# A change to a kernel

A Trainium2 kernel in Tile for eight cores. Each change is traced through the code before it is run; then its result is given, and at the end why.

## The inputs

From the reference program:

~~~python
kernel_name = 'mk_flamingo_gated_d1_seqx_r8_07eef5'
~~~

The reference program's inputs, by name, type and shape, before any split over the cores:

~~~text
x: bfloat16 [4, 256, 256]
ctx_512: bfloat16 [4, 1601, 64]
g_xattn: bfloat16 [1]
g_ffn: bfloat16 [1]
L0_xattn_Wq: bfloat16 [2048, 256]
L0_xattn_w_kc_q: bfloat16 [16, 128, 192]
L0_xattn_w_kc_kv: bfloat16 [16, 128, 64]
L0_xattn_W_qr: bfloat16 [16, 192, 64]
L0_xattn_W_kr: bfloat16 [16, 64, 64]
L0_xattn_Wo: bfloat16 [256, 2048]
L0_ffn_w1: bfloat16 [1024, 256]
L0_ffn_g1: bfloat16 [256]
L0_ffn_w2: bfloat16 [1024, 256]
L0_ffn_g2: bfloat16 [256]
L0_ffn_w3: bfloat16 [256, 1024]
L0_ffn_g3: bfloat16 [1024]
~~~

## The kernel

This version passes the check below.

~~~python
import math
import ml_dtypes
import numpy as np
import concourse.bass as bass
import concourse.tile as tile
from concourse import mybir
from concourse.masks import make_identity
F = mybir.dt.float32
B = mybir.dt.bfloat16
H16 = mybir.dt.float16
ACT = mybir.ActivationFunctionType
OP = mybir.AluOpType
X = mybir.AxisListType.X
ALL = ("core_a", "core_b", "hbm")
MAGIC = 1536.0
NT = 13
R = 124
L = 1601
C0 = 4
C1 = 9
def input_shard_spec():
    return {
        "x": (("core_a", "core_b"), "hbm", None),
        "ctx_512": (("core_a", "core_b"), None, None),
        "L0_xattn_Wq": (ALL, None),
        "L0_xattn_w_kc_q": (ALL, None, None),
        "L0_xattn_w_kc_kv": (ALL, None, None),
        "L0_xattn_W_qr": (ALL, None, None),
        "L0_xattn_W_kr": (ALL, None, None),
        "L0_xattn_Wo": (None, ALL),
        "L0_ffn_w1": (ALL, None),
        "L0_ffn_w2": (ALL, None),
        "L0_ffn_w3": (None, ALL),
    }
def _rows():
    p, t = np.meshgrid(np.arange(R), np.arange(NT), indexing="ij")
    return np.where(p < R - 1, NT * p + t, L - NT + t)
def _rope_table():
    inv = (1.0 / 10000.0 ** (np.arange(0, 64, 2, dtype=np.float32) / 64)).astype(np.float32)
    f = np.arange(L, dtype=np.float32)[:, None] * inv[None, :]
    sin = np.repeat(np.sin(f), 2, axis=-1)
    cos = np.repeat(np.cos(f), 2, axis=-1)
    sin[:, :32] = -sin[:, :32]
    tab = np.stack([cos, sin], axis=1)[_rows()]
    return np.ascontiguousarray(tab).astype(ml_dtypes.bfloat16)
def kernel(tc, ins, outs):
    nc = tc.nc
    groups = [list(range(8))]
    x_in = ins["x"][0, :, :]
    ctx_in = ins["ctx_512"][0, :, :]
    rope_d = nc.inline_tensor(_rope_table(), name="rope_c")
    with tc.sbuf_pool(name="sb", bufs=1) as sb, tc.sbuf_pool(name="pp", bufs=3) as ppool, tc.psum_pool(
        name="ps", bufs=1
    ) as ps:
        def s_tile(dtype=F):
            return ps.tile([128, 1024] if dtype == F else [128, 2048], dtype, tag="s", bufs=2, name="s")
        def b_tile(tag, dtype=F):
            return ps.tile([128, 512] if dtype == F else [128, 1024], dtype, tag=tag, name=tag)
        def flat(ap):
            names = "abcd"[: len(ap.shape) - 1]
            return ap.rearrange("p %s -> p (%s)" % (" ".join(names), " ".join(names)))
        order = tc.manual_schedule(
            engines={
                mybir.EngineType.PE,
                mybir.EngineType.DVE,
                mybir.EngineType.Activation,
                mybir.EngineType.Pool,
                mybir.EngineType.SP,
            }
        )
        order.__enter__()
        dz = sb.tile([128, 512], B, name="dz")
        nc.vector.memset(dz[:], 0.0)
        warm_t = [None]
        def warm_bank(tag):
            warm_t[0] = s_tile() if tag == "s" else b_tile(tag)
        def warm(n, cols, rhs=None):
            for _ in range(n):
                nc.tensor.matmul(
                    warm_t[0][:, 0:cols], dz[:, 0:128], dz[:, 0:cols] if rhs is None else rhs,
                    start=True, stop=True, skip_group_check=True,
                )
        warm_bank("avC")
        warm(5, 512)
        wq = sb.tile([128, 2, 256], B, name="wq")
        kcq = sb.tile([128, 2, 192], B, name="kcq")
        wqr = sb.tile([96, 2, 2, 64], B, name="wqr")
        wkr = sb.tile([128, 64], B, name="wkr")
        xt = sb.tile([128, 256], B, name="xt")
        kv = sb.tile([R, NT, 64], B, name="kv")
        rope = sb.tile([R, NT, 2, 64], B, name="rope")
        gx = sb.tile([128, 2], B, name="gx")
        g12 = sb.tile([128, 2, 256], B, name="g12")
        g3 = sb.tile([128, 1024], B, name="g3")
        kckv = sb.tile([128, 2, 64], B, name="kckv")
        wo = sb.tile([128, 2, 256], B, name="wo")
        wf = sb.tile([128, 3, 256], B, name="wf")
        ident = sb.tile([128, 128], B, name="ident")
        nc.sync.dma_start(out=wq[:], in_=ins["L0_xattn_Wq"][:, :].rearrange("(p s) d -> p s d", s=2))
        nc.scalar.dma_start(
            out=kcq[:],
            in_=ins["L0_xattn_w_kc_q"][:, :, :].rearrange("h k q -> (h k) q").rearrange("(p s) q -> p s q", s=2),
        )
        nc.gpsimd.dma_start(
            out=kv[R - 1 : R, :, :], in_=ctx_in[L - NT : L, :].rearrange("(p t) d -> p t d", p=1)
        )
        nc.sync.dma_start(out=xt[:], in_=x_in)
        nc.scalar.dma_start(out=wqr[:], in_=ins["L0_xattn_W_qr"][:, :, :].rearrange("h (p c) r -> p h c r", c=2))
        nc.gpsimd.dma_start(out=wkr[:], in_=ins["L0_xattn_W_kr"][:, :, :].rearrange("h d r -> (h d) r"))
        kv_src = ctx_in[0 : NT * (R - 1), :].rearrange("(p t) d -> p t d", t=NT)
        nc.sync.dma_start(out=kv[0 : R - 1, 0:C0, :], in_=kv_src[:, 0:C0, :])
        nc.scalar.preload_act_table_set("natural_log_exp_and_others")
        nc.sync.dma_start(out=rope[:, 0:C0], in_=rope_d[:, 0:C0, :, :])
        nc.sync.dma_start(out=kv[0 : R - 1, C0:NT, :], in_=kv_src[:, C0:NT, :])
        nc.sync.dma_start(out=rope[:, C0:NT], in_=rope_d[:, C0:NT, :, :])
        nc.sync.dma_start(out=wo[:], in_=ins["L0_xattn_Wo"][:, :].rearrange("(c p) k -> p c k", c=2))
        nc.sync.dma_start(out=kckv[:], in_=ins["L0_xattn_w_kc_kv"][:, :, :].rearrange("h k d -> k h d"))
        nc.sync.dma_start(out=wf[:, 0, :], in_=ins["L0_ffn_w1"][:, :])
        nc.sync.dma_start(out=wf[:, 1, :], in_=ins["L0_ffn_w2"][:, :])
        nc.sync.dma_start(
            out=wf[:, 2, :].rearrange("p (c k) -> p c k", c=2),
            in_=ins["L0_ffn_w3"][:, :].rearrange("(c p) k -> p c k", c=2),
        )
        nc.sync.dma_start(out=gx[:, 0:1], in_=ins["g_xattn"][:].partition_broadcast(128))
        nc.sync.dma_start(out=gx[:, 1:2], in_=ins["g_ffn"][:].partition_broadcast(128))
        for j, nm in enumerate(("L0_ffn_g1", "L0_ffn_g2")):
            nc.sync.dma_start(out=g12[:, j, :], in_=ins[nm][:].partition_broadcast(128))
        nc.sync.dma_start(out=g3[:], in_=ins["L0_ffn_g3"][:].partition_broadcast(128))
        make_identity(nc, ident[:])
        cst = sb.tile([128, 4], F, name="cst")
        for i, v in enumerate((1e-5, 1e-13, 0.5, -0.5)):
            nc.gpsimd.memset(cst[:, i : i + 1], v)
        magic = sb.tile([128, 1], F, name="magic")
        nc.gpsimd.memset(magic[:], MAGIC)
        lnk = sb.tile([128, 1], F, name="lnk")
        nc.gpsimd.memset(lnk[:], math.log(1.27e6))
        nmagic = sb.tile([128, 1], F, name="nmagic")
        nc.gpsimd.memset(nmagic[:], -MAGIC)
        kva = sb.tile([R, NT, 66], B, name="kva")
        nc.gpsimd.memset(kva[:, :, 64:66], 1.0)
        ones = sb.tile([128, 128], F, name="ones")
        nc.gpsimd.memset(ones[:], 1.0 / 262144.0)
        identh = sb.tile([128, 128], H16, name="identh")
        aown = sb.tile([128, 2, 128], B, name="aown")
        aev = sb.tile([128, 8, 2, 128], B, name="aev")
        bown = sb.tile([128, 1024], B, name="bown")
        bev = sb.tile([128, 8, 1024], B, name="bev")
        wabs = sb.tile([128, 3], F, name="wabs")
        sev = sb.tile([128, 8, 3], F, name="sev")
        wsend = sb.tile([128, 768], B, name="wsend")
        wev = sb.tile([128, 8, 768], B, name="wev")
        pid_v = nc.vector.partition_id()
        pid_g = nc.gpsimd.partition_id()
        coll = tc.collective(replica_groups=groups, shared_outs=[aev[:], sev[:], bev[:], wev[:]], sems=4)
        cc = coll.__enter__()
        sa, ss, sbb, sw = cc.sems
        st1 = sb.tile([128, 6], F, name="st1")
        mv1 = sb.tile([128, 2], F, name="mv1")
        rs1 = sb.tile([128, 2], F, name="rs1")
        xn = sb.tile([128, 256], B, name="xn")
        xnT = sb.tile([128, 2, 128], B, name="xnT")
        t1 = sb.tile([R, NT, 64], B, name="t1")
        t2 = sb.tile([R, NT, 64], B, name="t2")
        kvT = sb.tile([128, NT, 128], B, name="kvT")
        qT = sb.tile([128, 8, 128], B, name="qT")
        c1 = sb.tile([96, 2, 2, 256], B, name="c1")
        wT = sb.tile([128, 320], B, name="wT")
        m1 = sb.tile([96, 2, 128], B, name="m1")
        def rope_sin(t0, t1_):
            ts = slice(t0, t1_)
            nc.gpsimd.tensor_tensor(t2[:, ts, 0:32], kv[:, ts, 32:64], rope[:, ts, 1, 0:32], op=OP.mult)
            nc.gpsimd.tensor_tensor(t2[:, ts, 32:64], kv[:, ts, 0:32], rope[:, ts, 1, 32:64], op=OP.mult)
        def rope_cos(t0, t1_):
            ts = slice(t0, t1_)
            nc.vector.tensor_tensor(t1[:, ts, :], kv[:, ts, :], rope[:, ts, 0, :], op=OP.mult)
        def rope_add(t0, t1_):
            ts = slice(t0, t1_)
            nc.vector.tensor_tensor(kva[:, ts, 0:64], t1[:, ts, :], t2[:, ts, :], op=OP.add)
        def kvt_mm(t0, t1_, tag):
            kp = b_tile(tag, B)
            for t in range(t0, t1_):
                for j in range(2):
                    nc.tensor.transpose(
                        kp[64 * j : 64 * (j + 1), 128 * (t - t0) : 128 * (t - t0) + R], kva[:, t, 0:64], ident[0:R, 0:R]
                    )
            return kp[:, 0 : 128 * (t1_ - t0)].rearrange("p (t c) -> p t c", c=128)[:, :, 0:R]
        c1p = [b_tile("avA"), b_tile("avB")]
        for c in range(2):
            for s in range(2):
                for h in range(2):
                    nc.tensor.matmul(
                        c1p[h][0:96, 256 * c : 256 * (c + 1)],
                        kcq[64 * h : 64 * (h + 1), s, c::2],
                        wq[64 * h : 64 * (h + 1), s, :],
                        start=(s == 0),
                        stop=(s == 1),
                    )
        nc.vector.bn_stats(st1[:], xt[:])
        nc.vector.bn_aggr(mv1[:], st1[:])
        nc.scalar.activation(rs1[:, 0:1], mv1[:, 1:2], ACT.Ln, bias=cst[:, 0:1])
        nc.vector.tensor_copy(flat(c1[:, 1]), c1p[1][0:96, :])
        nc.scalar.copy(flat(c1[:, 0]), c1p[0][0:96, :])
        nc.scalar.activation(rs1[:, 1:2], rs1[:, 0:1], ACT.Exp, scale=-0.5)
        rope_sin(0, C0)
        wtp0 = b_tile("m", B)
        for h in range(2):
            nc.tensor.transpose(
                wtp0[:, 128 + 96 * h : 128 + 96 * (h + 1)],
                wqr[:, h, :, :].rearrange("p c r -> p (c r)"),
                ident[0:96, 0:96],
            )
        nc.tensor.transpose(wtp0[0:64, 0:128], wkr[:], ident[:])
        nc.tensor.transpose(wtp0[64:128, 0:128], wkr[:], ident[:])
        nc.vector.tensor_copy(wT[:], wtp0[:, 0:320])
        rope_cos(0, C0)
        warm(2, 256)
        m1p, m1q = s_tile(), s_tile()
        for h in range(2):
            for c, mp in ((0, m1p), (1, m1q)):
                nc.tensor.matmul(
                    mp[0:96, 64 * h : 64 * (h + 1)],
                    wT[64 * c : 64 * (c + 1), 128 + 96 * h : 128 + 96 * (h + 1)],
                    wT[64 * c : 64 * (c + 1), 64 * h : 64 * (h + 1)],
                    start=True,
                    stop=True,
                )
        nc.scalar.copy(m1[:, 1, :], m1q[0:96, 0:128])
        nc.vector.tensor_copy(m1[:, 0, :], m1p[0:96, 0:128])
        nc.vector.tensor_scalar(xn[:], xt[:], mv1[:, 0:1], rs1[:, 1:2], op0=OP.subtract, op1=OP.mult)
        rope_add(0, C0)
        warm(1, 256)
        ap_ = b_tile("avA")
        for h in range(2):
            for dc in range(2):
                for c in range(2):
                    nc.tensor.matmul(
                        ap_[:, 128 * dc + 64 * h : 128 * dc + 64 * (h + 1)],
                        c1[:, h, c, 128 * dc : 128 * (dc + 1)],
                        m1[:, c, 64 * h : 64 * (h + 1)],
                        start=(c == 0),
                        stop=(c == 1),
                    )
        xtp = b_tile("m", B)
        for c in range(2):
            nc.tensor.transpose(xtp[:, 128 * c : 128 * (c + 1)], xn[:, 128 * c : 128 * (c + 1)], ident[:])
        nc.scalar.copy(flat(xnT[:]), xtp[:, 0:256])
        nc.vector.tensor_copy(flat(aown[:]), ap_[:, 0:256])
        rope_cos(C0, C1)
        rope_sin(C0, C1)
        gt = sb.tile([128, 2], F, name="gt")
        gate = sb.tile([128, 2], F, name="gate")
        cc.remote_dma_broadcast_einops(
            aev[:].rearrange("p r c d -> p r (c d)"), flat(aown[:]), remote_sem=sa, repeat="R p f -> S p R f"
        )
        rope_sin(C1, NT)
        warm(2, 256)
        nc.scalar.copy(kvT[:, 0:C0, 0:R], kvt_mm(0, C0, "avB"))
        nc.gpsimd.tensor_scalar(gt[:], gx[:], 40.0, None, op0=OP.min)
        nc.scalar.activation(gt[:], gt[:], ACT.Exp, scale=2.0)
        nc.gpsimd.tensor_scalar(gt[:], gt[:], 1.0, None, op0=OP.add)
        warm(2, 256)
        qop = b_tile("m")
        for c in range(2):
            nc.tensor.matmul(qop[:, 0:128], aown[:, c, :], xnT[:, c, :], start=(c == 0), stop=(c == 1))
        rope_add(C0, C1)
        nc.vector.tensor_copy(qT[:, 0, :], qop[:, 0:128])
        warm(2, 512)
        kvt1 = kvt_mm(C0, C1, "avC")
        rope_cos(C1, NT)
        nc.gpsimd.tensor_copy(identh[:], ident[:])
        items = [(0, t) for t in range(NT)]
        items += [(j, t) for t in range(NT) for j in (1, 2)]
        items += [(j, t) for t in range(NT) for j in (3, 4)]
        items += [(j, t) for t in range(NT) for j in (5, 6)] + [(7, t) for t in range(NT)]
        units = [items[4 * u : 4 * u + 4] for u in range(len(items) // 4)]
        s_of, p_of = {}, {}
        ctxn = sb.tile([128, 16, 64], B, name="ctxn")
        rden = sb.tile([128, 16], F, name="rden")
        ctxT = sb.tile([128, 8, 128], B, name="ctxT")
        first_of_bank = set()
        banks = {}
        def scores(u):
            st = s_of[u] = s_tile()
            it = units[u]
            i = 0
            while i < 4:
                n = 1
                while i + n < 4 and it[i + n] == (it[i][0] + n, it[i][1]):
                    n += 1
                j, t = it[i]
                for par in range(2):
                    nc.tensor.matmul(
                        st[0:R, 512 * par + 128 * i : 512 * par + 128 * (i + n)],
                        kvT[64 * par : 64 * (par + 1), t, 0:R],
                        qT[64 * par : 64 * (par + 1), j : j + n, :],
                        start=True,
                        stop=True,
                    )
                i += n
        def exps(u):
            p = p_of[u] = ppool.tile([R, 2, 4, 128], B, name="p")
            nc.scalar.activation(flat(p[:]), s_of.pop(u)[0:R, :], ACT.Exp)
        def where(j):
            if j < 3:
                return "avA", 2 * j
            if j < 5:
                return "avB", 2 * (j - 3)
            return "avA2", 2 * (j - 5)
        def av(u):
            p = p_of.pop(u)
            for i, (j, t) in enumerate(units[u]):
                rows = R if t >= NT - 2 else R - 1
                key, o = where(j)
                fresh = key not in banks
                if fresh:
                    banks[key] = b_tile(key[0:3])
                for par in range(2):
                    nc.tensor.matmul(
                        banks[key][:, 65 * (o + par) : 65 * (o + par + 1)],
                        p[0:rows, par, i, :],
                        kva[0:rows, t, 0:65],
                        start=fresh and par == 0,
                        stop=t == NT - 1,
                        skip_group_check=True,
                    )
        def normalise(j0, n):
            key, o = where(j0)
            a3 = banks[key][:, 65 * o : 65 * (o + 2 * n)].rearrange("p (j d) -> p j d", d=65)
            hs = slice(2 * j0, 2 * (j0 + n))
            nc.vector.reciprocal(rden[:, hs].unsqueeze(2), a3[:, :, 64:65])
            nc.vector.tensor_tensor(
                ctxn[:, hs, :], a3[:, :, 0:64], rden[:, hs].unsqueeze(2).to_broadcast([128, 2 * n, 64]), op=OP.mult
            )
        def ctx_t(j0, n):
            cp = b_tile("m", B)
            for i in range(n):
                j = j0 + i
                nc.tensor.transpose(cp[:, 128 * i : 128 * (i + 1)], flat(ctxn[:, 2 * j : 2 * j + 2, :]), ident[:])
            nc.vector.tensor_copy(flat(ctxT[:, j0 : j0 + n, :]), cp[:, 0 : 128 * n])
        def b_of(j):
            return bown[:, :] if j == 0 else bev[:, j - 1, :]
        scores(0)
        exps(0)
        nc.vector.tensor_copy(kvT[:, C0:C1, 0:R], kvt1)
        rope_add(C1, NT)
        scores(1)
        kvt2 = kvt_mm(C1, NT, "avB")
        cc.wait_inc(sa, 16, acquire=[aev[:]])
        nc.vector.tensor_copy(aev[:, bass.ds(pid_v, 1), :, :], aev[:, 7:8, :, :])
        nc.vector.tensor_copy(kvT[:, C1:NT, 0:R], kvt2)
        def q_of(tag, j0, n):
            qp = b_tile(tag)
            for i in range(n):
                for c in range(2):
                    nc.tensor.matmul(
                        qp[:, 128 * i : 128 * (i + 1)], aev[:, j0 - 1 + i, c, :], xnT[:, c, :], start=(c == 0), stop=(c == 1)
                    )
            nc.vector.tensor_copy(flat(qT[:, j0 : j0 + n, :]), qp[:, 0 : 128 * n])
        q_of("m", 1, 2)
        ath = sb.tile([128, 3], F, name="ath")
        woT = sb.tile([128, 2, 256], B, name="woT")
        b32 = sb.tile([128, 256], F, name="b32")
        bs = sb.tile([128, 1], F, name="bs")
        def out_weights_a():
            wop = b_tile("m", B)
            for h in range(2):
                for c in range(2):
                    nc.tensor.transpose(
                        wop[:, (2 * h + c) * 128 : (2 * h + c + 1) * 128], wo[:, c, 128 * h : 128 * (h + 1)], ident[:]
                    )
            nc.vector.tensor_copy(flat(woT[:]), wop[:, 0:512])
        def gates():
            nc.vector.reciprocal(gt[:], gt[:])
            nc.gpsimd.tensor_scalar(gate[:], gt[:], -2.0, 1.0, op0=OP.mult, op1=OP.add)
        def out_weights_b():
            bp = b_tile("m")
            for h in range(2):
                nc.tensor.matmul(bp[64 * h : 64 * (h + 1), 0:256], kckv[:, h, :], woT[:, h, :], start=True, stop=True)
            nc.vector.tensor_scalar(
                b32[:], bp[:, 0:256], gate[:, 0:1], None, op0=OP.mult, op1=OP.add, accum_out=bs[:]
            )
            nc.gpsimd.tensor_copy(bown[:, 768:1024], b32[:])
            nc.vector.tensor_scalar(bs[:], bs[:], 1.0 / 256.0, None, op0=OP.mult)
            for j in range(2):
                nc.vector.scalar_tensor_tensor(
                    bown[:, 256 * j : 256 * (j + 1)], b32[:], bs[:], g12[:, j, :], op0=OP.subtract, op1=OP.mult
                )
            nc.vector.tensor_scalar(bown[:, 512:768], b32[:], bs[:], None, op0=OP.subtract)
            cc.remote_dma_broadcast_einops(bev[:], bown[:], remote_sem=sbb, repeat="R p f -> S p R f")
        smean = sb.tile([128, 3], F, name="smean")
        def weight_means():
            for j in range(3):
                nc.vector.tensor_reduce(
                    wabs[:, j : j + 1], wf[:, j, :], axis=X, op=OP.add, apply_absolute_value=True
                )
            cc.remote_dma_broadcast_einops(sev[:], wabs[:], remote_sem=ss, repeat="R p f -> S p R f")
        def ternary():
            cc.wait_inc(ss, 16, acquire=[sev[:]])
            ssum = sb.tile([128, 3], F, name="ssum")
            nc.vector.tensor_reduce(ssum[:], sev[:].rearrange("p r j -> p j r"), axis=X, op=OP.add)
            sp = b_tile("m")
            nc.tensor.matmul(sp[:, 0:3], ones[:], ssum[:], start=True, stop=True)
            nc.vector.tensor_copy(smean[:], sp[:, 0:3])
        th = sb.tile([128, 2, 3], F, name="th")
        lt = sb.tile([128, 3, 256], B, name="lt")
        tern = sb.tile([128, 3, 256], B, name="tern")
        def ternary_b():
            k_th = math.atanh(0.5)
            nc.vector.tensor_scalar(th[:, 1, :], smean[:], 1e-8, -k_th, op0=OP.add, op1=OP.mult)
            nc.vector.tensor_scalar(th[:, 0, :], smean[:], 1e-8, k_th, op0=OP.add, op1=OP.mult)
            for j in range(3):
                nc.vector.tensor_scalar(lt[:, j, :], wf[:, j, :], th[:, 1, j : j + 1], None, op0=OP.is_lt)
                nc.vector.scalar_tensor_tensor(
                    tern[:, j, :], wf[:, j, :], th[:, 0, j : j + 1], lt[:, j, :], op0=OP.is_gt, op1=OP.subtract
                )
        def ternary_c():
            wtp = b_tile("m", B)
            for j in range(3):
                for c in range(2):
                    nc.tensor.transpose(
                        wtp[:, (2 * j + c) * 128 : (2 * j + c + 1) * 128], tern[:, j, 128 * c : 128 * (c + 1)], ident[:]
                    )
            nc.vector.tensor_copy(wsend[:], wtp[:, 0:768])
            cc.remote_dma_broadcast_einops(wev[:], wsend[:], remote_sem=sw, repeat="R p f -> S p R f")
        def dequant():
            an = sb.tile([128, 3], F, name="an")
            ad = sb.tile([128, 3], F, name="ad")
            nc.gpsimd.tensor_scalar(ad[:], smean[:], -1.0, 1.0, op0=OP.mult, op1=OP.add)
            nc.vector.reciprocal(ad[:], ad[:])
            nc.gpsimd.tensor_scalar(an[:], smean[:], 1.0, None, op0=OP.add)
            nc.gpsimd.tensor_tensor(an[:], an[:], ad[:], op=OP.mult)
            nc.scalar.activation(ath[:], an[:], ACT.Ln)
            nc.gpsimd.tensor_scalar(ath[:], ath[:], 0.5, None, op0=OP.mult)
            nc.gpsimd.tensor_tensor(ath[:, 2:3], ath[:, 2:3], gate[:, 1:2], op=OP.mult)
        xhi = sb.tile([128, 4, 256], B, name="xhi")
        xlo = sb.tile([128, 3, 256], B, name="xlo")
        xf = sb.tile([128, 3, 256], F, name="xf")
        def residual():
            nc.vector.tensor_scalar(xf[:, 2, :], xt[:], mv1[:, 0:1], None, op0=OP.subtract)
            for j in range(2):
                nc.gpsimd.tensor_tensor(xf[:, j, :], xf[:, 2, :], g12[:, j, :], op=OP.mult)
            nc.gpsimd.tensor_copy(xhi[:, 0:3, :], xf[:])
            nc.gpsimd.tensor_copy(xhi[:, 3, :], xt[:])
        def residual_low():
            nc.gpsimd.tensor_tensor(xlo[:], xf[:], xhi[:, 0:3, :], op=OP.subtract)
        def o_start(part, o):
            if part == 2:
                nc.tensor.matmul(o[:, 256:512], ident[:], xhi[:, 3, :], start=False, stop=False, skip_group_check=True)
                return
            v = slice(0, 2) if part == 0 else slice(2, 3)
            n = 512 if part == 0 else 256
            nc.tensor.matmul(o[:, 0:n], ident[:], flat(xhi[:, v, :]), start=True, stop=False, skip_group_check=True)
        def o_low(part):
            v = slice(0, 2) if part == 0 else slice(2, 3)
            n = 512 if part == 0 else 256
            nc.tensor.matmul(
                o12[part][:, 0:n], ident[:], flat(xlo[:, v, :]), start=False, stop=False, skip_group_check=True
            )
        def o_add(part, o, j):
            a, b = ((0, 512), (512, 768), (768, 1024))[part]
            nc.tensor.matmul(
                o[:, 256:512] if part == 2 else o[:, 0 : b - a], ctxT[:, j, :], b_of(j)[:, a:b],
                start=False, stop=(j == 7), skip_group_check=True,
            )
        def b_arrived():
            cc.wait_inc(sbb, 16, acquire=[bev[:]])
            nc.gpsimd.tensor_copy(bev[:, bass.ds(nc.gpsimd.partition_id(), 1), :], bev[:, 7:8, :])
        o12 = [None, None]
        def begin_o(part, tag):
            o12[part] = b_tile(tag)
            o_start(part, o12[part])
        def add(*pj):
            return [lambda p=p, j=j: o_add(p, o12[p], j) for p, j in pj]
        todo = {
            0: [gates, residual, weight_means],
            1: [out_weights_a],
            3: [out_weights_b, residual_low],
            5: [lambda: q_of("avC", 3, 3)],
            6: [lambda: q_of("avB", 6, 2)],
            8: [ternary],
            9: [lambda: normalise(0, 3), ternary_b],
            11: [lambda: ctx_t(0, 3), b_arrived],
            12: [lambda: begin_o(0, "avC")],
            13: [lambda: o_low(0)],
            14: [ternary_c],
            15: add((0, 0)) + [dequant],
            16: add((0, 1)) + [lambda: normalise(3, 2)],
            17: add((0, 2)),
            18: [lambda: ctx_t(3, 2), lambda: begin_o(1, "avB"), lambda: o_low(1)],
            19: add((0, 3), (1, 0)),
            20: add((0, 4), (1, 1)),
            21: add((1, 2), (1, 3)),
            22: add((1, 4)) + [lambda: normalise(5, 2)],
            23: [lambda: ctx_t(5, 2)],
            24: add((0, 5), (0, 6), (1, 5), (1, 6)),
        }
        nu = len(units)
        for u in range(nu):
            if u + 1 < nu:
                exps(u + 1)
            if u + 2 < nu:
                scores(u + 2)
            if u < nu - 1:
                av(u)
            for f in todo.get(u, ()):
                f()
        av(nu - 1)
        warm_bank("s")
        normalise(7, 1)
        warm(2, 512)
        ctx_t(7, 1)
        o_add(1, o12[1], 7)
        o_add(0, o12[0], 7)
        cc.wait_inc(sw, 16, acquire=[wev[:]])
        coll.__exit__(None, None, None)
        o1, o2 = o12
        sqj = sb.tile([128, 256], B, name="sqj")
        vs = sb.tile([128, 4], F, name="vs")
        nc.scalar.activation(sqj[:], o2[:, 0:256], ACT.Square, accum_out=vs[:, 0:1])
        nc.scalar.activation(vs[:, 1:2], vs[:, 0:1], ACT.Ln, scale=(1.0 + 1e-8) / 256.0, bias=cst[:, 1:2])
        nc.scalar.activation(vs[:, 2:3], vs[:, 1:2], ACT.Exp, scale=-0.5, bias=lnk[:])
        am = sb.tile([128, 2], F, name="am")
        ra = sb.tile([128, 2], F, name="ra")
        sc = sb.tile([128, 2], F, name="sc")
        rr = sb.tile([128, 2], F, name="rr")
        for j in range(2):
            nc.vector.tensor_reduce(
                am[:, j : j + 1], o1[:, 256 * j : 256 * (j + 1)], axis=X, op=OP.max, apply_absolute_value=True
            )
        for j in range(2):
            nc.vector.reciprocal(ra[:, j : j + 1], am[:, j : j + 1])
        for j in range(2):
            nc.vector.tensor_scalar(sc[:, j : j + 1], ra[:, j : j + 1], 127.0, vs[:, 2:3], op0=OP.mult, op1=OP.min)
        o_start(2, o2)
        for j in range(8):
            o_add(2, o2, j)
        nc.scalar.preload_act_table_set("silu_and_others")
        qh = sb.tile([128, 2, 256], H16, name="qh")
        qqT = sb.tile([128, 4, 128], B, name="qqT")
        nc.vector.tensor_scalar(qh[:, 0, :], o1[:, 0:256], sc[:, 0:1], MAGIC, op0=OP.mult, op1=OP.add)
        nc.vector.tensor_scalar(qh[:, 1, :], o1[:, 256:512], sc[:, 1:2], MAGIC, op0=OP.mult, op1=OP.add)
        warm(1, 256)
        for j, tag in ((0, "m"), (1, "avA")):
            qtp = b_tile(tag, H16)
            for c in range(2):
                nc.tensor.transpose(
                    qtp[:, c * 128 : (c + 1) * 128], qh[:, j, 128 * c : 128 * (c + 1)], identh[:]
                )
            if j == 0:
                nc.vector.tensor_scalar(flat(qqT[:, 0:2, :]), qtp[:, 0:256], MAGIC, None, op0=OP.subtract)
                warm(1, 256)
            else:
                nc.vector.tensor_scalar(flat(qqT[:, 2:4, :]), qtp[:, 0:256], MAGIC, None, op0=OP.subtract)
        nc.vector.reciprocal(rr[:], sc[:])
        nc.vector.tensor_scalar(rr[:], rr[:], vs[:, 2:3], 1.0 / 1.27e6, op0=OP.mult, op1=OP.mult)
        nc.vector.tensor_tensor(rr[:], rr[:], ath[:, 0:2], op=OP.mult)
        uu = {}
        for j, n in ((0, 0), (0, 1), (1, 0), (1, 1)):
            u_ = uu[j, n] = s_tile() if n == 0 else b_tile("avA" if j == 0 else "avC")
            for c in range(2):
                nc.tensor.matmul(
                    u_[:, 0:512],
                    qqT[:, 2 * j + c, :],
                    wev[:, 4 * n : 4 * n + 4, (2 * j + c) * 128 : (2 * j + c + 1) * 128],
                    start=(c == 0),
                    stop=(c == 1),
                )
        sl = [sb.tile([128, 512], B, name="sl%d" % n) for n in range(2)]
        hh = [sb.tile([128, 512], B, name="hh%d" % n) for n in range(2)]
        hga = sb.tile([128, 2, 512], B, name="hga")
        hg = [hga[:, 0, :], hga[:, 1, :]]
        sq = sb.tile([128, 512], B, name="sq")
        ssq = sb.tile([128, 2], F, name="ssq")
        tm = sb.tile([128, 2], F, name="tm")
        x1 = sb.tile([128, 256], F, name="x1")
        nc.vector.tensor_copy(x1[:], o2[:, 256:512])
        for n in range(2):
            nc.scalar.activation(sl[n][:], uu[0, n][:, 0:512], ACT.Silu, scale=rr[:, 0:1])
            nc.vector.scalar_tensor_tensor(hh[n][:], uu[1, n][:, 0:512], rr[:, 1:2], sl[n][:], op0=OP.mult, op1=OP.mult)
        for n in range(2):
            nc.scalar.activation(sq[:], hh[n][:], ACT.Square, scale=1.0 / (32.0 * 1.27e6), accum_out=ssq[:, n : n + 1])
            nc.vector.tensor_tensor(hg[n], hh[n][:], g3[:, 512 * n : 512 * (n + 1)], op=OP.mult)
        nc.vector.tensor_reduce(tm[:, 0:1], flat(hga[:]), axis=X, op=OP.max, apply_absolute_value=True)
        warm_bank("s")
        warm(3, 512, hh[0][:])
        warm(3, 512, hh[1][:])
        warm(3, 512, hg[1])
        base = sb.tile([128, 1], F, name="base")
        lim = sb.tile([128, 1], F, name="lim")
        t3 = sb.tile([128, 2], F, name="t3")
        sc3 = sb.tile([128, 1], F, name="sc3")
        r3 = sb.tile([128, 2], F, name="r3")
        nc.gpsimd.tensor_scalar(base[:], ssq[:, 0:1], 1e-8 / 1.27e6**2, None, op0=OP.add)
        nc.gpsimd.tensor_tensor(base[:], base[:], ssq[:, 1:2], op=OP.add)
        nc.gpsimd.tensor_tensor(lim[:], base[:], cst[:, 3:4], op=OP.pow)
        nc.vector.reciprocal(t3[:, 1:2], tm[:, 0:1])
        nc.vector.tensor_scalar(sc3[:], t3[:, 1:2], 127.0, lim[:], op0=OP.mult, op1=OP.min)
        hq = [sb.tile([128, 256], H16, name="hq%d" % n) for n in range(4)]
        hT = [sb.tile([128, 2, 128], B, name="hT%d" % n) for n in range(4)]
        for n in (0, 1, 3, 2):
            src = hg[n // 2][:, 256 * (n % 2) : 256 * (n % 2 + 1)]
            if n == 2:
                nc.scalar.activation(hq[n][:], src, ACT.Identity, scale=sc3[:], bias=magic[:])
            else:
                nc.vector.tensor_scalar(hq[n][:], src, sc3[:], MAGIC, op0=OP.mult, op1=OP.add)
        yp = b_tile("avB")
        hps = {}
        for n, tag in ((0, "m"), (1, "avA"), (3, "avC"), (2, "s")):
            hp = hps[n] = s_tile(H16) if tag == "s" else b_tile(tag, H16)
            for r in range(2):
                nc.tensor.transpose(hp[:, 128 * r : 128 * (r + 1)], hq[n][:, 128 * r : 128 * (r + 1)], identh[:])
            if n == 2:
                nc.scalar.activation(flat(hT[n][:]), hp[:, 0:256], ACT.Identity, bias=nmagic[:])
            else:
                nc.vector.tensor_scalar(flat(hT[n][:]), hp[:, 0:256], MAGIC, None, op0=OP.subtract)
        for k, n in enumerate((0, 1, 3, 2)):
            for r in range(2):
                nc.tensor.matmul(
                    yp[:, 0:256], hT[n][:, r, :], wev[:, 2 * n + r, 512:768], start=(k + r == 0), stop=(k + r == 4)
                )
        nc.vector.reciprocal(r3[:, 0:1], sc3[:])
        nc.vector.tensor_scalar(r3[:, 0:1], r3[:, 0:1], lim[:], 1.0 / 1.27e6, op0=OP.mult, op1=OP.mult)
        nc.vector.tensor_tensor(r3[:, 0:1], r3[:, 0:1], ath[:, 2:3], op=OP.mult)
        y = sb.tile([128, 256], B, name="y")
        nc.vector.scalar_tensor_tensor(y[:], yp[:, 0:256], r3[:, 0:1], x1[:], op0=OP.mult, op1=OP.add)
        yev = sb.tile([128, 8, 256], B, name="yev")
        with tc.collective(replica_groups=groups, shared_outs=[yev[:]], sems=1) as cc2:
            (sy,) = cc2.sems
            cc2.remote_dma_broadcast_einops(yev[:], y[:], remote_sem=sy, repeat="R p f -> S p R f")
            cc2.wait_inc(sy, 16, acquire=[yev[:]])
        out = outs[0][:, :, :].rearrange("b s d -> (b s) d").rearrange("(r p) d -> p r d", r=8)
        nc.sync.dma_start(out=out, in_=yev[:])
        order.__exit__(None, None, None)
~~~

## The check

Each version is built for the chip and then run in the instruction-level simulator with its race detector on. The run must end, and the outputs must be finite and agree with the reference within bounds. A version can fail by a data race, a semaphore race, a deadlock, NaN or inf, wrong values, a read of memory that it has not written, or a refusal by the build. The simulator fills memory that was never written with NaN and refuses most reads of bytes that still belong to an earlier tile. Tile gives a tile its slot at its first write; tiles of one tag take their slots in the order in which the code first writes them, while other ready work may be reordered; a deadlock over slots is found when the kernel is built. The race detector takes semaphore waits and drains, with what follows from them, as order. Queue order serves between TensorE's matmuls and transposes, except in the row-tile case below; on another engine it does not order a compute instruction's write after an earlier compute instruction's read, whatever the distance. It also counts as data races, when nothing orders them, two engines on one PSUM bank and 32-partition quadrant, reads included; two matmuls from different row tiles of one tiling mode into one bank and quadrant; and two Pool instructions in which different Q7 cores both read or both write the same 16 partitions, the cores being counted from each operand's start partition. A wait on an engine's compute instruction covers its earlier compute instructions. Most reads of SBUF or PSUM bytes last written under another tensor's name are refused, padding included.

## Change 1, to the kernel above

~~~diff
--- before.py
+++ after.py
@@ -96,17 +96,17 @@
         wo = sb.tile([128, 2, 256], B, name="wo")
         wf = sb.tile([128, 3, 256], B, name="wf")
         ident = sb.tile([128, 128], B, name="ident")
-        nc.sync.dma_start(out=wq[:], in_=ins["L0_xattn_Wq"][:, :].rearrange("(p s) d -> p s d", s=2))
+        nc.sync.dma_start(out=wqr[:], in_=ins["L0_xattn_W_qr"][:, :, :].rearrange("h (p c) r -> p h c r", c=2))
         nc.scalar.dma_start(
             out=kcq[:],
             in_=ins["L0_xattn_w_kc_q"][:, :, :].rearrange("h k q -> (h k) q").rearrange("(p s) q -> p s q", s=2),
         )
+        nc.gpsimd.dma_start(out=wkr[:], in_=ins["L0_xattn_W_kr"][:, :, :].rearrange("h d r -> (h d) r"))
+        nc.sync.dma_start(out=wq[:], in_=ins["L0_xattn_Wq"][:, :].rearrange("(p s) d -> p s d", s=2))
+        nc.scalar.dma_start(out=xt[:], in_=x_in)
         nc.gpsimd.dma_start(
             out=kv[R - 1 : R, :, :], in_=ctx_in[L - NT : L, :].rearrange("(p t) d -> p t d", p=1)
         )
-        nc.sync.dma_start(out=xt[:], in_=x_in)
-        nc.scalar.dma_start(out=wqr[:], in_=ins["L0_xattn_W_qr"][:, :, :].rearrange("h (p c) r -> p h c r", c=2))
-        nc.gpsimd.dma_start(out=wkr[:], in_=ins["L0_xattn_W_kr"][:, :, :].rearrange("h d r -> (h d) r"))
         kv_src = ctx_in[0 : NT * (R - 1), :].rearrange("(p t) d -> p t d", t=NT)
         nc.sync.dma_start(out=kv[0 : R - 1, 0:C0, :], in_=kv_src[:, 0:C0, :])
         nc.scalar.preload_act_table_set("natural_log_exp_and_others")
@@ -184,6 +184,16 @@
                         kp[64 * j : 64 * (j + 1), 128 * (t - t0) : 128 * (t - t0) + R], kva[:, t, 0:64], ident[0:R, 0:R]
                     )
             return kp[:, 0 : 128 * (t1_ - t0)].rearrange("p (t c) -> p t c", c=128)[:, :, 0:R]
+        wtp0 = b_tile("m", B)
+        for h in range(2):
+            nc.tensor.transpose(
+                wtp0[:, 128 + 96 * h : 128 + 96 * (h + 1)],
+                wqr[:, h, :, :].rearrange("p c r -> p (c r)"),
+                ident[0:96, 0:96],
+            )
+        nc.tensor.transpose(wtp0[0:64, 0:128], wkr[:], ident[:])
+        nc.tensor.transpose(wtp0[64:128, 0:128], wkr[:], ident[:])
+        nc.vector.tensor_copy(wT[:], wtp0[:, 0:320])
         c1p = [b_tile("avA"), b_tile("avB")]
         for c in range(2):
             for s in range(2):
@@ -195,25 +205,6 @@
                         start=(s == 0),
                         stop=(s == 1),
                     )
-        nc.vector.bn_stats(st1[:], xt[:])
-        nc.vector.bn_aggr(mv1[:], st1[:])
-        nc.scalar.activation(rs1[:, 0:1], mv1[:, 1:2], ACT.Ln, bias=cst[:, 0:1])
-        nc.vector.tensor_copy(flat(c1[:, 1]), c1p[1][0:96, :])
-        nc.scalar.copy(flat(c1[:, 0]), c1p[0][0:96, :])
-        nc.scalar.activation(rs1[:, 1:2], rs1[:, 0:1], ACT.Exp, scale=-0.5)
-        rope_sin(0, C0)
-        wtp0 = b_tile("m", B)
-        for h in range(2):
-            nc.tensor.transpose(
-                wtp0[:, 128 + 96 * h : 128 + 96 * (h + 1)],
-                wqr[:, h, :, :].rearrange("p c r -> p (c r)"),
-                ident[0:96, 0:96],
-            )
-        nc.tensor.transpose(wtp0[0:64, 0:128], wkr[:], ident[:])
-        nc.tensor.transpose(wtp0[64:128, 0:128], wkr[:], ident[:])
-        nc.vector.tensor_copy(wT[:], wtp0[:, 0:320])
-        rope_cos(0, C0)
-        warm(2, 256)
         m1p, m1q = s_tile(), s_tile()
         for h in range(2):
             for c, mp in ((0, m1p), (1, m1q)):
@@ -224,8 +215,16 @@
                     start=True,
                     stop=True,
                 )
+        nc.vector.bn_stats(st1[:], xt[:])
+        nc.vector.bn_aggr(mv1[:], st1[:])
+        nc.scalar.activation(rs1[:, 0:1], mv1[:, 1:2], ACT.Ln, bias=cst[:, 0:1])
+        nc.vector.tensor_copy(flat(c1[:, 1]), c1p[1][0:96, :])
+        nc.scalar.copy(flat(c1[:, 0]), c1p[0][0:96, :])
         nc.scalar.copy(m1[:, 1, :], m1q[0:96, 0:128])
         nc.vector.tensor_copy(m1[:, 0, :], m1p[0:96, 0:128])
+        nc.scalar.activation(rs1[:, 1:2], rs1[:, 0:1], ACT.Exp, scale=-0.5)
+        rope_sin(0, C0)
+        rope_cos(0, C0)
         nc.vector.tensor_scalar(xn[:], xt[:], mv1[:, 0:1], rs1[:, 1:2], op0=OP.subtract, op1=OP.mult)
         rope_add(0, C0)
         warm(1, 256)
@@ -258,13 +257,11 @@
         nc.gpsimd.tensor_scalar(gt[:], gx[:], 40.0, None, op0=OP.min)
         nc.scalar.activation(gt[:], gt[:], ACT.Exp, scale=2.0)
         nc.gpsimd.tensor_scalar(gt[:], gt[:], 1.0, None, op0=OP.add)
-        warm(2, 256)
         qop = b_tile("m")
         for c in range(2):
             nc.tensor.matmul(qop[:, 0:128], aown[:, c, :], xnT[:, c, :], start=(c == 0), stop=(c == 1))
         rope_add(C0, C1)
         nc.vector.tensor_copy(qT[:, 0, :], qop[:, 0:128])
-        warm(2, 512)
         kvt1 = kvt_mm(C0, C1, "avC")
         rope_cos(C1, NT)
         nc.gpsimd.tensor_copy(identh[:], ident[:])
@@ -340,6 +337,8 @@
         def b_of(j):
             return bown[:, :] if j == 0 else bev[:, j - 1, :]
         scores(0)
+        warm_bank("avB")
+        warm(3, 512)
         exps(0)
         nc.vector.tensor_copy(kvT[:, C0:C1, 0:R], kvt1)
         rope_add(C1, NT)
@@ -422,13 +421,14 @@
                     )
             nc.vector.tensor_copy(wsend[:], wtp[:, 0:768])
             cc.remote_dma_broadcast_einops(wev[:], wsend[:], remote_sem=sw, repeat="R p f -> S p R f")
+        an = sb.tile([128, 3], F, name="an")
+        ad = sb.tile([128, 3], F, name="ad")
         def dequant():
-            an = sb.tile([128, 3], F, name="an")
-            ad = sb.tile([128, 3], F, name="ad")
             nc.gpsimd.tensor_scalar(ad[:], smean[:], -1.0, 1.0, op0=OP.mult, op1=OP.add)
             nc.vector.reciprocal(ad[:], ad[:])
             nc.gpsimd.tensor_scalar(an[:], smean[:], 1.0, None, op0=OP.add)
             nc.gpsimd.tensor_tensor(an[:], an[:], ad[:], op=OP.mult)
+        def dequant_b():
             nc.scalar.activation(ath[:], an[:], ACT.Ln)
             nc.gpsimd.tensor_scalar(ath[:], ath[:], 0.5, None, op0=OP.mult)
             nc.gpsimd.tensor_tensor(ath[:, 2:3], ath[:, 2:3], gate[:, 1:2], op=OP.mult)
@@ -486,12 +486,12 @@
             15: add((0, 0)) + [dequant],
             16: add((0, 1)) + [lambda: normalise(3, 2)],
             17: add((0, 2)),
-            18: [lambda: ctx_t(3, 2), lambda: begin_o(1, "avB"), lambda: o_low(1)],
-            19: add((0, 3), (1, 0)),
-            20: add((0, 4), (1, 1)),
-            21: add((1, 2), (1, 3)),
-            22: add((1, 4)) + [lambda: normalise(5, 2)],
-            23: [lambda: ctx_t(5, 2)],
+            18: [lambda: ctx_t(3, 2), lambda: begin_o(1, "avB")],
+            19: add((0, 3)) + [dequant_b],
+            20: add((0, 4)),
+            21: [lambda: o_low(1)] + add((1, 0)),
+            22: add((1, 1), (1, 2)) + [lambda: normalise(5, 2)],
+            23: [lambda: ctx_t(5, 2)] + add((1, 3), (1, 4)),
             24: add((0, 5), (0, 6), (1, 5), (1, 6)),
         }
         nu = len(units)
~~~

### Trace

1. The hunks in the diff's order.
- DMA hunk: `wqr` moves from the scalar queue to sync, `xt` from sync to scalar. `wkr` now precedes `kv[R - 1 : R]` on gpsimd, and `wq` follows `wqr` on sync.
- The `wtp0` block (tag "m", one bank, copied into `wT`) moves above the `c1p` matmuls (tags "avA", "avB").
- `bn_stats`, `bn_aggr`, Ln, the two `c1` copies, Exp, `rope_sin(0, C0)` and `rope_cos(0, C0)` now follow the `m1p`/`m1q` matmuls (tag "s"). One `warm(2, 256)` goes.
- `warm(2, 256)` before `qop` and `warm(2, 512)` before `kvt1` go (bank "avC").
- After `scores(0)`: new `warm_bank("avB")` and `warm(3, 512)`.
- `an`, `ad` are allocated outside the function. `dequant` is split and `dequant_b` runs at unit 19.
- `todo`: `o_low(1)` moves from 18 to 21, and the part 1 adds move to 21, 22 and 23.

2. DMA hunk. Could a changed queue make a transfer illegal? `wqr` and `xt` only swap between SP and ACT, both hardware descriptor generation by the Trainium skill's DMA page, and neither transfer accumulates or casts more than it did. `wkr` and the last `kv` row stay on the Pool queue. Destinations are disjoint tiles, so order among them carries no data. Readers come later in the code: `wqr` and `wkr` by the transposes, `xt` by `bn_stats`, `kv` by `rope_sin`. Tile puts a wait on each. Closed.

3. Early PE stream. In written order: `warm(5, 512)` into avC, four `wtp0` transposes, eight `c1p` matmuls, four `m1` matmuls. The transposes read `ident`, written on Pool by `make_identity`, whose Pool predecessors are only the two DMA issues. The `m1` matmuls need `wT`, hence `nc.vector.tensor_copy(wT[:], wtp0[:, 0:320])`. Is something that waits on PE ahead of that copy on DVE? The only DVE compute before it is `memset` of `dz`. The `m1` matmuls therefore cannot be caught behind `bn_stats` or a `c1` copy. No cycle there.

4. DVE and ACT after that.
- DVE: `wT` copy, `bn_stats`, `bn_aggr`, `c1[:, 1]` copy, `m1[:, 0]` copy, `rope_cos`, `xn`, `rope_add`.
- ACT: Ln, `c1[:, 0]` copy, `m1[:, 1]` copy, Exp.

Ln needs `mv1` from DVE and `cst` from Pool. The ACT copies need PE results that depend only on DMA and `wT`. Exp needs Ln. `xn` needs Exp through `rs1[:, 1:2]`, and nothing in ACT before Exp needs `xn` or `rope_cos`. `rope_add` needs Pool's `rope_sin`, which needs `kv` and `rope` by DMA. The dependencies are acyclic. `rs1` column 0 is written before Exp reads it.

5. PSUM slots at the start. Space is "s" 2 x 4 KiB (four banks) and avA, avB, avC, m one bank each: eight banks, unchanged. First writes per tag:
- m: `wtp0`, `xtp`, `qop`.
- avA: `c1p[0]`, `ap_`.
- avB: `c1p[1]`, the first `kp`, then the new warm tile.
- s: `m1p`, `m1q`, `scores(0)`.

Each successor waits for a reader written earlier: `xtp` for the `wT` copy, `ap_` for ACT's `c1` copy, the first `kp` for DVE's `c1` copy, `scores(0)` for an `m1` copy. No slot wait points forward.

6. Row tiles. Do two row tiles meet in one bank with the warm matmuls gone? `c1p[h]` puts rows 0-63 in avA and rows 64-127 in avB. `m1p` and `m1q` put c=0 and c=1 in different "s" slots. `scores` puts `par` 0 and 1 at columns 0 and 512, hence in different 2 KiB banks. The `wtp0` transposes take inputs of 96 or 128 partitions from partition 0. When the avB bank passes from `c1p[1]` to `kp`, DVE's copy lies between. Distinct row tiles never share a bank here without a copy between, and no removed warm matmul separated any that did.

7. Removed warm calls. `warm_t[0]` is the avC tile and its last use is now `warm(2, 256)` before `kvt_mm(0, C0, "avB")`. `kvt1 = kvt_mm(C0, C1, "avC")` comes after it on PE. The warm tile has no reader, so its release follows that matmul. Nothing waited on the deleted ones for data. Closed.

8. New warm in avB. `warm_bank("avB")` makes an F tile [128, 512], one bank. Its first write must wait for the first `kp` to be released. `kp` is read by `nc.scalar.copy(kvT[:, 0:C0, 0:R], ...)`; unit 0 is (0,0)...(0,3), so `scores(0)` already waits for that copy through `kvT`. The warm matmuls then write 512 fp32 columns, one bank, from `dz`, zeroed by the first `memset`.

Does the tile outlive the next avB user? `kvt2 = kvt_mm(C1, NT, "avB")` follows `scores(1)` on PE, and no `warm` is called before `warm_bank("s")` after the loop. `scores(1)` needs `kvT[:, C0:C1]`, copied by DVE from avC; that copy needs only `kvt1`, earlier on PE. So PE reaches `kvt2`.

`kvt2` writes both partition halves, columns 128k to 128k+R, k 0..3, and returns `[:, :, 0:R]`, exactly the bytes written; no warm bytes are read under another name. The avB order goes on to `q_of("avB", 6, 2)` as before.

9. `dequant` split. At unit 15: `ad`, reciprocal on DVE, `an`, product. At 19 ACT takes Ln of `an` and Pool scales `ath`. `an` and `ad` have one writer path and no other user under those names; moving the `sb.tile` call does not move the first write. `smean` is written at unit 8. `gate` is written by Pool at unit 0 after DVE's reciprocal. `ath` is first read after the loop, by `rr` and `r3`. Ln runs after `exps(20)`, before `preload_act_table_set("silu_and_others")`, with the exp/ln set still active. It needs only Pool work four units older. Closed.

10. `todo` counts.
- Part 0: j 0, 1, 2 at 15, 16, 17; 3 at 19; 4 at 20; 5, 6 at 24; 7 after the loop.
- Part 1: 0 at 21; 1, 2 at 22; 3, 4 at 23; 5, 6 at 24; 7 after the loop.

Each j occurs once per part. With 104 items there are 26 units, so 24 exists.

Inputs: `ctxT` 0-2 at unit 11, 3-4 at 18, 5-6 at 23, all ahead of use. `bev` arrives at 11 through `b_arrived`. `xlo` is written at 3.

Could the later `o_low(1)` meet cleared bits? `begin_o(1, "avB")` at 18 issues `start=True` over columns 0:256 and sets their bits. The avB bank has no other start until `o_start(2, o2)`, which itself uses `start=False` on columns 256:512. So `o_low(1)` at 21 and the adds accumulate. In avB, `begin_o` still follows `normalise(3, 2)` at 16, the last reader of the j 3-4 sums.

11. Same-engine overwrites. In the moved DVE and ACT lines, destinations are each written once before use; no moved line overwrites something an earlier instruction on its engine read. Pool order is unchanged for compute: in `dequant_b` ACT writes `ath` first, and Tile puts a wait on each of the two Pool updates in place.

12. Weighing. No step left a fault. Reordered fp32 sums in part 1 change rounding only. The riskiest new access is the warm tile in avB between two `kvt_mm` tiles; it closes with `kvt2 = kvt_mm(C1, NT, "avB")`, which comes after that tile's last `warm` on PE and rewrites every byte it reads. The forecast is that the version passes.

Verdict before the run: it passes the check (chance of passing: 92 in 100).

### Result

The version passed the check.

## Why change 1 passed

A near version deadlocked:

~~~text
concourse.bass_interp.DeadlockException: Deadlock detected!
Tile avC_273 (needed by I-274, InstMatmult from kernel.py::183) is waiting for a slot of tag 'avC' (without tag= or offset=, a tile's tag is its name) of pool 'ps' (bufs=1); all of that tag's slots are held by avC_107.
If the tiles on a line above must be live at the same time, raise bufs= for their tag or give some of them another tag.
Core 0, ins I-275, InstMatmult from kernel.py::183 deadlocked waiting for instruction I-274, InstMatmult from kernel.py::183 to start in instruction I-275
[cut]
~~~

From that version to this one:

~~~diff
--- before.py
+++ after.py
@@ -338,4 +338,5 @@
             return bown[:, :] if j == 0 else bev[:, j - 1, :]
         scores(0)
+        warm_bank("avB")
         warm(3, 512)
         exps(0)
~~~

The riskiest spot is the new `warm(3, 512)` after `scores(0)`. `warm` writes to whatever tile `warm_t[0]` names, and before that point this is the opening avC tile. The line `warm_bank("avB")` redirects it.

Without that line, the three matmuls would be later accesses of the old avC tile, issued after `kvt1 = kvt_mm(C0, C1, "avC")`. The tag has one slot, so the new tile's first transpose would wait for the old tile's release. That release would wait for matmuls behind the transpose on PE, whose order `manual_schedule` fixes. The message shows this: `avC_273`, needed by I-274, waits for the slot held by `avC_107`. The latter is the opening warm tile, the only avC tile first written before `kvt1`, and the only differing line is `warm_bank("avB")`.

In the passing version the last avC warm is `warm(2, 256)` ahead of `kvt_mm(0, C0, "avB")`, so its release lies before `kvt1` on PE. The new avB tile waits for ACT's copy of the first `kp`, which `scores(0)` already needs. `kvt2` follows `scores(1)`, after the three warm matmuls. The deciding rule, that a slot frees only after the old tile's last access, comes from the code with the message.

The trace in hindsight. The forecast was right, for the right cause. Steps 7 and 8 decide it: the last avC warm use precedes `kvt1`, and the avB warm tile sits between two `kvt_mm` tiles with waits pointing backwards on PE. Step 9 has false words: `ath` is "first read after the loop". The two Pool updates in `dequant_b` read it at unit 19; they follow ACT's write, so the step's finding stands. Step 12 is wrong that part 1's fp32 sums are reordered: `begin_o`, `o_low(1)` and the adds for j 0 to 7 reach that bank in the same order as before, some of them later, so no rounding changes there. The other recounted numbers hold: 104 items, 26 units, one add per part and j. The pass settles, for the checker, the doubts over slot order, the later `o_low(1)` and the split `dequant`; it settles nothing about the chip.

To carry over. When a helper writes through a saved tile and calls to it are moved or added under a manual schedule, check which tile the handle names there and whether a newer tile of the same single-slot tag is first written earlier on that engine.
